# Graph attention layer, then batch-normalised graph convolution, both with residuals

A Trainium2 kernel in raw Bass, and a series of changes to it. Each change is traced through the code, then its result is given.

The kernel takes eight batches in turn, each as 16 tiles of 128 rows of the transposed adjacency. For each tile Scalar writes a Relu into one of four `scores` buffers, Vector completes the leaky score and takes the row maximum, Scalar exponentiates, Pool scales `h` by the reciprocal sum, and PE accumulates into `acc0`; odd tiles after the first batch are split into high and low parts. Between these matmuls PE runs `layer1` of the preceding batch into `acc1`, which frees adjacency slots that SP refills. After the last batch the batch-norm statistics are combined and the stored `y` and `xp` are read back for the output. Every order between engines comes from counting semaphores, most of whose targets are computed from the batch number and the tile or chunk.

## The reference

~~~python
import numpy as np
import jax
import jax.numpy as jnp
def _softmax(x, axis=-1):
    return jax.nn.softmax(x, axis=axis)
def _gelu(x):
    return jax.nn.gelu(x, approximate=True)
def _silu(x):
    return jax.nn.silu(x)
def _sigmoid(x):
    return jax.nn.sigmoid(x)
def _layernorm(x, axis=-1, eps=1e-05):
    m = jnp.mean(x, axis=axis, keepdims=True)
    v = jnp.var(x, axis=axis, keepdims=True)
    return (x - m) / jnp.sqrt(v + eps)
def _scatter_add(tgt, idx, src, axis=0):
    return tgt.at[idx].add(src)
def _segment_sum(src, seg, n):
    return jax.ops.segment_sum(src, seg, n)
kernel_name = 'mk_adj_seq_d2_adj_r2_4c0839'
def setup_inputs(seed: int=0):
    np.random.seed(seed)
    _w = jnp.asarray
    def _rec_inputs():
        import jax
        import jax.numpy as jnp
        _gk = jax.random.key(seed)
        x = -0.0005207 + 1.001 * jax.random.normal(jax.random.fold_in(_gk, 1), (8, 2048, 128), jnp.float32)
        _a = jax.random.bernoulli(jax.random.fold_in(_gk, 2), 0.000976562, (8, 2048, 2048))
        _a = jnp.logical_or(_a, jnp.swapaxes(_a, -1, -2))
        _a = jnp.logical_or(_a, jnp.eye(2048, dtype=bool))
        _af = _a.astype(jnp.float32)
        _af = _af * jax.random.uniform(jax.random.fold_in(_gk, 3), (8, 2048, 2048), jnp.float32, 0.05, 1)
        adj = _af
        return (x, adj)
    x, adj = _rec_inputs()
    def _L0_gnn_setup():
        import jax, jax.numpy as jnp
        import numpy as np
        ALPHA = 0.2
        key = jax.random.key(seed)
        ks = jax.random.split(key, 6)
        B, N, F_IN, F_OUT = (4, 2048, 128, 128)
        return {'input': jax.random.normal(ks[0], (B, N, F_IN), dtype=jnp.float32), 'adj': jax.random.uniform(ks[1], (B, N, N), dtype=jnp.float32), 'W': jax.random.normal(ks[2], (F_IN, F_OUT), dtype=jnp.float32) * (np.sqrt(2.0) / np.sqrt(F_IN)), 'a1': jax.random.normal(ks[3], (F_OUT, 1), dtype=jnp.float32) * 0.1, 'a2': jax.random.normal(ks[4], (F_OUT, 1), dtype=jnp.float32) * 0.1, 'bias': jax.random.normal(ks[5], (N, F_OUT), dtype=jnp.float32) * 0.02}
    _L0_gnn_all = _L0_gnn_setup()
    _L0_gnn_in = {k: v for k, v in _L0_gnn_all.items() if k in ('W', 'a1', 'a2', 'bias')}
    del _L0_gnn_all
    def _L1_gnn_setup():
        import jax, jax.numpy as jnp
        import numpy as np
        BN_EPS = 1e-05
        key = jax.random.key(seed)
        k1, k2, k3, k4 = jax.random.split(key, 4)
        B, N, F = (4, 2048, 128)
        x = jax.random.normal(k1, (B, N, F), dtype=jnp.float32)
        adj = jax.random.uniform(k2, (B, N, N), dtype=jnp.float32)
        W = jax.random.normal(k3, (F, F), dtype=jnp.float32) * (1.0 / np.sqrt(F))
        b = jax.random.normal(k4, (F,), dtype=jnp.float32) * 0.01
        gamma = jnp.ones((F,), dtype=jnp.float32)
        beta = jnp.zeros((F,), dtype=jnp.float32)
        return {'x': x, 'adj': adj, 'W': W, 'b': b, 'gamma': gamma, 'beta': beta}
    _L1_gnn_all = _L1_gnn_setup()
    _L1_gnn_in = {k: v for k, v in _L1_gnn_all.items() if k in ('W', 'b', 'gamma', 'beta')}
    del _L1_gnn_all
    return {'x': x, 'adj': adj, 'L0_gnn_W': _L0_gnn_in['W'], 'L0_gnn_a1': _L0_gnn_in['a1'], 'L0_gnn_a2': _L0_gnn_in['a2'], 'L0_gnn_bias': _L0_gnn_in['bias'], 'L1_gnn_W': _L1_gnn_in['W'], 'L1_gnn_b': _L1_gnn_in['b'], 'L1_gnn_gamma': _L1_gnn_in['gamma'], 'L1_gnn_beta': _L1_gnn_in['beta']}
def reference(x, adj, L0_gnn_W, L0_gnn_a1, L0_gnn_a2, L0_gnn_bias, L1_gnn_W, L1_gnn_b, L1_gnn_gamma, L1_gnn_beta):
    import jax
    import jax.numpy as jnp
    def _L0_gnn_ref(input, adj, W, a1, a2, bias):
        import jax, jax.numpy as jnp
        import numpy as np
        ALPHA = 0.2
        h = jnp.einsum('bnf,fo->bno', input, W)
        f1 = h @ a1
        f2 = h @ a2
        e = f1 + jnp.swapaxes(f2, 1, 2)
        e = jnp.where(e >= 0, e, ALPHA * e)
        attention = jax.nn.softmax(adj * e, axis=1)
        h_prime = jnp.einsum('bij,bjo->bio', attention, h) + bias[None, :, :]
        return h_prime + input
    def _L1_gnn_ref(x, adj, W, b, gamma, beta):
        import jax, jax.numpy as jnp
        import numpy as np
        BN_EPS = 1e-05
        support = jnp.einsum('bnd,df->bnf', x, W) + b
        y = jnp.einsum('bnm,bmf->bnf', adj, support)
        mean = jnp.mean(y, axis=(0, 1))
        var = jnp.mean(jnp.square(y - mean), axis=(0, 1))
        y = (y - mean) * jax.lax.rsqrt(var + BN_EPS) * gamma + beta
        y = jax.nn.relu(y)
        return y + x
    x = _L0_gnn_ref(x, adj, L0_gnn_W, L0_gnn_a1, L0_gnn_a2, L0_gnn_bias)
    x = _L1_gnn_ref(x, adj, L1_gnn_W, L1_gnn_b, L1_gnn_gamma, L1_gnn_beta)
    return x
_drawn_inputs = setup_inputs
def setup_inputs(seed=0):
    import zlib
    import numpy as np
    out = dict(_drawn_inputs(seed))
    spreads = {'L1_gnn_gamma': (1.0, 0.2), 'L1_gnn_beta': (0.0, 0.1)}
    factors = {'L0_gnn_bias': 2.853, 'L1_gnn_b': 8.0}
    for name, (base, spread) in spreads.items():
        noise = np.random.default_rng([zlib.crc32(name.encode()), seed]).standard_normal(out[name].shape)
        drawn = base * np.exp(spread * noise) if base else spread * noise
        out[name] = jnp.asarray(drawn.astype(out[name].dtype))
    for name, factor in factors.items():
        out[name] = (out[name] * factor).astype(out[name].dtype)
    return out
~~~

## The kernel

This version passes the check below.

~~~python
from contextlib import ExitStack
import concourse.bass as bass
from concourse import mybir
F32 = mybir.dt.float32
F32R = mybir.dt.float32r
ALU = mybir.AluOpType
ACT = mybir.ActivationFunctionType
ALPHA = 0.2
BN_EPS = 1e-5
P = 128
FA1, FA2, FB2 = 2, 0, 1
SCRATCH = 1024
class Batch:
    def __init__(self, n, half, par):
        self.n, self.half, self.par = n, half, par
    def next(self):
        return Batch(self.n + 1, self.half if self.par == 0 else self.half + 1, 1 - self.par)
    def prev(self):
        return Batch(self.n - 1, self.half if self.par == 1 else self.half - 1, 1 - self.par)
def build(nc, adjT, xT, biasT, W, WT, a12, W1, b1, gamma, beta, outT):
    B, F, N = xT.shape
    NT = N // P
    CH = 512
    NC = N // CH
    TC = CH // P
    PRE = 2
    SLOTS = NT + PRE
    ER = 4
    SPLIT = [1, 3, 5, 7, 9, 11, 13, 15]
    WHOLE = [t for t in range(NT) if t not in SPLIT]
    NS = NC * len(SPLIT)
    SIGMA = list(range(PRE, NT - 2)) + [1, NT - 2, NT - 1, 0]
    assert NT % ER == 0 and len(SPLIT) % 2 == 0 and NT - 1 in SPLIT and 0 in WHOLE
    assert F == P and B == 8 and NT == 16 and sorted(SIGMA) == list(range(NT))
    def slot_of(par, t):
        return NT + t if (par and t < PRE) else t
    X_STAGE = {0: slot_of(1, 0), 1: slot_of(1, 1), **{b: NT + 1 - b for b in range(2, B)}}
    STAGED = set(X_STAGE.values())
    with ExitStack() as ctx:
        def sb(name, shape, dt=F32):
            return ctx.enter_context(nc.sbuf_tensor(name, shape, dt))
        def sb_two_types(name, name_r, shape):
            place = -(-nc.sbuf_base // 32) * 32
            tensor = sb(name, shape)
            return tensor, nc.alloc_sbuf_tensor_at(name_r, shape, F32R, offset=place)
        def sem(name):
            return ctx.enter_context(nc.semaphore(name))
        f1_rows = nc.dram_tensor("f1_rows", [B, N], F32, kind="Internal").ap()
        xp_dram = nc.dram_tensor("xp_dram", [B, P, N], F32, kind="Internal").ap()
        y_dram = nc.dram_tensor("y_dram", [B, P, N], F32, kind="Internal").ap()
        slots = [sb(f"adj_slot{s}", [P, N]) for s in range(SLOTS)]
        scores, exp_lo = zip(*[sb_two_types(f"scores{e}", f"exp_lo{e}", [P, N]) for e in range(ER)])
        f1_all = [sb("f1_even", [P, N]), sb("f1_odd", [P, N])]
        region = [sb("region_even", [P, N]), sb("region_odd", [P, N])]
        exp_hi = [sb(f"exp_hi{c}", [P, CH], F32R) for c in range(NC)]
        hz, hz_lo = zip(*[sb_two_types(f"hz{e}", f"hz_lo{e}", [P, P]) for e in range(ER)])
        hz_hi = [sb(f"hz_hi{e}", [P, P], F32R) for e in range(2)]
        w_sb = sb("w_sb", [P, P])
        w1_sb = sb("w1_sb", [P, P])
        b1_sb = sb("b1_sb", [P, P])
        a12_sb = sb("a12_sb", [P, 2])
        wa_sb = sb("wa_sb", [P, 3])
        f12 = sb("f12", [P, B, NT, 2])
        mx = sb("mx", [P, ER])
        neg_mx = sb("neg_mx", [P, ER])
        zsum = sb("zsum", [P, ER])
        rz = sb("rz", [P, ER])
        stats = sb("stats", [P, B, NC, 6])
        mv = sb("mv", [P, 2])
        gb = sb("gb", [P, 2])
        eps = sb("eps", [P, 1])
        bn = sb("bn", [P, 4])
        wt_sb = scores[ER - 1][:, 0:P]
        ident = region[1][:, 0:P]
        f1_row = region[1][0:(B - 1) * NT, P:2 * P]
        wa1_cols = region[1][:, 2 * P:3 * P]
        fa1 = region[1][:, 3 * P:3 * P + (B - 1) * NT]
        acc0 = [ctx.enter_context(nc.psum_tensor(f"acc0_{c}", [P, CH], F32)) for c in range(NC)]
        acc1 = [ctx.enter_context(nc.psum_tensor(f"acc1_{c}", [P, CH], F32)) for c in range(NC)]
        slot_loaded = [sem(f"slot_loaded{s}") for s in range(SLOTS)]
        wt_loaded, w_loaded, w1_loaded = sem("wt_loaded"), sem("w_loaded"), sem("w1_loaded")
        a12_loaded, b1_loaded = sem("a12_loaded"), sem("b1_loaded")
        bias_loaded = [sem(f"bias_loaded{c}") for c in range(NC)]
        gb_loaded = sem("gb_loaded")
        f1_stored, f1_loaded = sem("f1_stored"), [sem("f1_loaded_even"), sem("f1_loaded_odd")]
        x_loaded = [sem(f"x_loaded{c}") for c in range(NC)]
        xp_stored = [sem(f"xp_stored{c}") for c in range(NC)]
        y_stored = [sem(f"y_stored{c}") for c in range(NC)]
        out_stored = sem("out_stored")
        wa_mm, f1_mm, f_mm, f_turned = sem("wa_mm"), sem("f1_mm"), sem("f_mm"), sem("f_turned")
        h_mm, sup_mm = sem("h_mm"), sem("sup_mm")
        whole_used = sem("whole_used")
        split_used = sem("split_used")
        l1_tile, l1_chunk = sem("l1_tile"), sem("l1_chunk")
        f1_out = sem("f1_out")
        hi_done, lo_done = sem("hi_done"), sem("lo_done")
        relu_out, exp_done = sem("relu_out"), sem("exp_done")
        h_out, y_out, sqrt_done, relu_done = sem("h_out"), sem("y_out"), sem("sqrt_done"), sem("relu_done")
        wa_out, f_out, row_out = sem("wa_out"), sem("f_out"), sem("row_out")
        leaky_done, score_begun = sem("leaky_done"), sem("score_begun")
        max_done, neg_done, rz_done = sem("max_done"), sem("neg_done"), sem("rz_done")
        xp_done, sup_out, stats_done = sem("xp_done"), sem("sup_out"), sem("stats_done")
        eps_set, mv_done, bn_done, sum_done = sem("eps_set"), sem("mv_done"), sem("bn_done"), sem("sum_done")
        hz_scaled = sem("hz_scaled")
        ident_set, hz_done, xb_done = sem("ident_set"), sem("hz_done"), sem("xb_done")
        def cols(c):
            return slice(c * CH, (c + 1) * CH)
        def tile_cols(t):
            return slice(t * P, (t + 1) * P)
        def adj_value(bt, t):
            if t == 0:
                return 16 * (bt.half + 1 + bt.par)
            if t < PRE:
                return 16 * (bt.n + 1)
            return 16 * (bt.n + 1 + (t in STAGED))
        def chunk_count(bt, t, c):
            return NS * bt.n + NC * SPLIT.index(t) + c + 1
        def wait_l0(eng, bt, t):
            if t in SPLIT:
                eng.wait_ge(split_used, chunk_count(bt, t, NC - 1))
            else:
                eng.wait_ge(whole_used, len(WHOLE) * bt.n + WHOLE.index(t) + 1)
        def wait_l1(eng, bt, k):
            if k == NT - 1:
                eng.wait_ge(l1_chunk, NC * (bt.n + 1))
            else:
                eng.wait_ge(l1_tile, (NT - 1) * bt.n + k + 1)
        def wait_ring(eng, bt, t):
            if t >= ER:
                wait_l0(eng, bt, t - ER)
            elif not is_first(bt):
                wait_l0(eng, bt.prev(), t - ER + NT)
        def is_first(bt):
            return isinstance(bt.n, int) and bt.n == 0
        def is_last(bt):
            return isinstance(bt.n, int) and bt.n == B - 1
        def steps(eng, step):
            step(Batch(0, 0, 0))
            with eng.Fori(0, (B - 2) // 2) as i:
                step(Batch(2 * i + 1, i, 1))
                step(Batch(2 * i + 2, i + 1, 0))
            step(Batch(B - 1, (B - 1) // 2, 1))
        loads = [(y_dram, b, "y") for b in range(B - 1)]
        order = [x for b in range(B - 1) for x in (("y", b), ("xp", b))] + [("xp", B - 1)]
        places = list(range(PRE)) + [slot_of(1, t) for t in SIGMA]
        home = dict(zip(order, places))
        earlier = {s: 0 for s in range(SLOTS)}
        for b in range(B):
            for t in range(NT):
                earlier[slot_of(b % 2, t)] += 1
        for s in STAGED:
            earlier[s] += 1
        for b in range(2, B):
            earlier[slot_of(b % 2, 1)] += 1
        block = ctx.enter_context(nc.Block())
        @block.sync
        def _(sp):
            def load_adj(bt, t):
                s = slot_of(bt.par, t)
                sp.dma_start(slots[s][:, :], adjT[bt.n, tile_cols(t), :]).then_inc(slot_loaded[s], 16)
            def load_x(b, s):
                sp.dma_start(slots[s][:, :], xT[b]).then_inc(slot_loaded[s], 16)
            def load_residual(bt, c):
                sp.wait_ge(hz_done, NT * bt.n + TC * (c + 1))
                sp.dma_start(region[bt.par][:, cols(c)], xT[bt.n][:, cols(c)]).then_inc(x_loaded[c], 16)
            def load_bias(bt):
                sp.wait_ge(leaky_done, NT * (bt.n + 1))
                for c in range(NC):
                    sp.dma_start(f1_all[bt.par][:, cols(c)], biasT[:, cols(c)]).then_inc(bias_loaded[c], 16)
            def store_xp(bt):
                for c in range(NC):
                    sp.wait_ge(xp_done, NC * bt.n + c + 1)
                    sp.dma_start(xp_dram[bt.n][:, cols(c)], region[bt.par][:, cols(c)]).then_inc(xp_stored[c], 16)
            def step(bt):
                nx = bt.next()
                if is_first(bt):
                    for k in range(NT):
                        if k + 1 >= NT:
                            continue
                        t = k + 1
                        if t > 2:
                            sp.wait_ge(relu_out, t - 1)
                        if t < B:
                            load_x(t, X_STAGE[t])
                        if t in STAGED:
                            sp.wait_ge(f_mm, NT + 1 - t + 1)
                        load_adj(bt, t)
                    sp.wait_ge(h_mm, NC)
                    load_adj(nx, 0)
                    for c in range(NC - 1):
                        load_residual(bt, c)
                    load_bias(bt)
                    load_residual(bt, NC - 1)
                else:
                    pv = bt.prev()
                    for k, t in enumerate(SIGMA):
                        wait_l1(sp, pv, k)
                        if t >= PRE:
                            load_adj(bt, t)
                        elif not is_last(bt):
                            if t == 1:
                                load_x(nx.n, slot_of(nx.par, 1))
                            else:
                                load_adj(nx, 0)
                        if k == 7:
                            load_residual(bt, 0)
                        if k == 11:
                            load_residual(bt, 1)
                        if k == 13:
                            load_bias(bt)
                        if k == 14:
                            load_residual(bt, 2)
                    load_residual(bt, 3)
                    for c in range(NC):
                        sp.wait_ge(y_out, NC * pv.n + c + 1)
                        sp.dma_start(y_dram[pv.n][:, cols(c)], region[pv.par][:, cols(c)]).then_inc(y_stored[c], 16)
                store_xp(bt)
                if not is_last(bt):
                    sp.wait_ge(h_mm, NC * (nx.n + 1))
                    load_adj(nx, 1)
            sp.dma_start(wt_sb[:, :], WT).then_inc(wt_loaded, 16)
            sp.dma_start(a12_sb[:, :], a12).then_inc(a12_loaded, 16)
            load_x(0, X_STAGE[0])
            sp.dma_start(w_sb[:, :], W).then_inc(w_loaded, 16)
            load_adj(Batch(0, 0, 0), 0)
            sp.dma_start(w1_sb[:, :], W1).then_inc(w1_loaded, 16)
            sp.dma_start(b1_sb[:, :], b1.partition_broadcast(P)).then_inc(b1_loaded, 16)
            sp.dma_start(gb[:, 0:1], gamma).then_inc(gb_loaded, 16)
            sp.dma_start(gb[:, 1:2], beta).then_inc(gb_loaded, 16)
            steps(sp, step)
            for c in range(NC):
                sp.wait_ge(y_stored[c], 16 * (B - 1))
                sp.wait_ge(xp_stored[c], 16 * B)
            for n, (what, b) in enumerate(order):
                if n >= PRE:
                    wait_l1(sp, Batch(B - 1, (B - 1) // 2, 1), n - PRE)
                s = home[what, b]
                src = y_dram if what == "y" else xp_dram
                sp.dma_start(slots[s][:, :], src[b]).then_inc(slot_loaded[s], 16)
            for b in [B - 1, *range(B - 1)]:
                n = 0 if b == B - 1 else b + 1
                sp.wait_ge(sum_done, n + 1)
                sp.dma_start(outT[b], slots[home["xp", b]][:, :]).then_inc(out_stored, 16)
            sp.wait_ge(out_stored, 16 * B)
        @block.tensor
        def _(pe):
            def f_columns(b):
                pe.wait_ge(slot_loaded[X_STAGE[b]], 16)
                if b > 0:
                    pe.wait_ge(f_out, b)
                for t in range(NT):
                    mm = pe.matmul(acc1[0][:, 3 * t:3 * t + 3], slots[X_STAGE[b]][:, tile_cols(t)], wa_sb[:, :],
                                   start=True, stop=True)
                mm.then_inc(f_mm, 1)
            def turn_f1():
                pe.wait_ge(f_out, B)
                pe.wait_ge(ident_set, 2)
                pe.transpose(acc1[1][0:(B - 1) * NT, 0:P], fa1, ident[:, :]).then_inc(f_turned, 1)
            def make_h(bt, x, banks, c):
                if not isinstance(bt.n, int) or bt.n >= 2:
                    pe.wait_ge(y_out, NC * (bt.n - 2) + c + 1)
                for q in range(TC):
                    mm = pe.matmul(banks[c][:, tile_cols(q)], x[:, tile_cols(TC * c + q)], w_sb[:, :],
                                   start=True, stop=True)
                mm.then_inc(h_mm, 1)
            def wait_acc0(bt, t, c):
                if t == 0 and is_first(bt):
                    pe.wait_ge(h_out, c + 1)
                elif t == 0:
                    pe.wait_ge(sup_out, NC * (bt.n - 1) + c + 1)
            def layer0(bt, t):
                e = t % ER
                pe.wait_ge(exp_done, NT * bt.n + t + 1)
                pe.wait_ge(hz_done, NT * bt.n + t + 1)
                for c in range(NC):
                    wait_acc0(bt, t, c)
                    mm = pe.matmul(acc0[c][:, :], hz[e][:, :], scores[e][:, cols(c)],
                                   start=(t == 0), stop=(t == NT - 1))
                    if t in SPLIT:
                        mm.then_inc(split_used, 1)
                if t in WHOLE:
                    mm.then_inc(whole_used, 1)
            def layer0_split(bt, t):
                e, m = t % ER, SPLIT.index(t)
                pe.wait_ge(hz_done, NT * bt.n + t + 1)
                for c in range(NC):
                    pe.wait_ge(lo_done, chunk_count(bt.prev(), t, c))
                    pe.matmul(acc0[c][:, :], hz_lo[e][:, :], exp_hi[c][:, :], start=False, stop=False)
                    pe.matmul(acc0[c][:, :], hz_hi[m % 2][:, :], exp_hi[c][:, :], start=False, stop=False)
                    pe.matmul(acc0[c][:, :], hz_hi[m % 2][:, :], exp_lo[e][:, cols(c)], start=False,
                              stop=(t == NT - 1)).then_inc(split_used, 1)
            def make_support(bt, c):
                pe.wait_ge(xp_done, NC * bt.n + c + 1)
                for q in range(TC):
                    mm = pe.matmul(acc0[c][:, tile_cols(q)], region[bt.par][:, tile_cols(TC * c + q)], w1_sb[:, :],
                                   start=True, stop=True)
                mm.then_inc(sup_mm, 1)
            def layer1(bt, k, last=False):
                t = SIGMA[k]
                if k == 0 or t % TC == 0:
                    pe.wait_ge(sup_out, NC * bt.n + t // TC + 1)
                for c in range(NC):
                    if k == 0 and not last:
                        pe.wait_ge(h_out, NC * (bt.n + 1) + c + 1)
                    elif k == 0:
                        pe.wait_ge(y_out, NC * (bt.n - 1) + c + 1)
                    mm = pe.matmul(acc1[c][:, :], region[bt.par][:, tile_cols(t)],
                                   slots[slot_of(bt.par, t)][:, cols(c)], start=(k == 0), stop=(k == NT - 1))
                    if k == NT - 1:
                        mm.then_inc(l1_chunk, 1)
                if k < NT - 1:
                    mm.then_inc(l1_tile, 1)
            def step(bt):
                nx = bt.next()
                ahead = 0
                for t in range(NT):
                    if is_first(bt):
                        if t + 1 < B:
                            f_columns(t + 1)
                    else:
                        while ahead < min(t + 2 if t >= 2 else t + 1, NT):
                            layer1(bt.prev(), ahead)
                            ahead += 1
                    if t in SPLIT and not is_first(bt):
                        layer0_split(bt, t)
                    else:
                        layer0(bt, t)
                    if is_first(bt) and t == B - 1:
                        turn_f1()
                if is_first(bt):
                    pe.wait_ge(row_out, 1)
                    pe.wait_ge(slot_loaded[X_STAGE[1]], 16)
                elif not is_last(bt):
                    pe.wait_ge(slot_loaded[slot_of(nx.par, 1)], 16 * nx.n)
                for c in range(NC):
                    if not is_last(bt):
                        make_h(nx, slots[slot_of(nx.par, 1)], acc1, c)
                    make_support(bt, c)
            pe.wait_ge(wt_loaded, 16)
            pe.wait_ge(a12_loaded, 16)
            pe.matmul(acc1[2][:, 0:2], wt_sb, a12_sb[:, :], start=True, stop=True).then_inc(wa_mm, 1)
            pe.wait_ge(slot_loaded[X_STAGE[0]], 16)
            pe.wait_ge(wa_out, 4)
            for c in range(NC):
                pe.matmul(acc0[c][:, :], wa1_cols, slots[X_STAGE[0]][:, cols(c)], start=True, stop=True)\
                    .then_inc(f1_mm, 1)
            f_columns(0)
            pe.wait_ge(w_loaded, 16)
            for c in range(NC):
                pe.wait_ge(f1_out, c + 1)
                make_h(Batch(0, 0, 0), slots[X_STAGE[0]], acc0, c)
            pe.wait_ge(w1_loaded, 16)
            steps(pe, step)
            for k in range(NT):
                layer1(Batch(B - 1, (B - 1) // 2, 1), k, last=True)
        @block.scalar
        def _(act):
            def store_f1():
                act.wait_ge(row_out, 1)
                act.dma_start(f1_rows[1:B].rearrange("b (t p) -> (b t) p", p=P), f1_row).then_inc(f1_stored, 16)
            def load_f1(bt):
                act.wait_ge(f1_stored, 16)
                if not (isinstance(bt.n, int) and bt.n < 2):
                    act.wait_ge(xb_done, NC * (bt.n - 1))
                act.dma_start(f1_all[bt.par][:, :], f1_rows[bt.n].partition_broadcast(P)).then_inc(f1_loaded[bt.par], 16)
            def positive_part(bt, t):
                if t == 0 and not is_first(bt):
                    act.wait_ge(f1_loaded[bt.par], 16 * (bt.half + bt.par))
                if t == 0 and is_first(bt):
                    act.wait_ge(f_out, 1)
                wait_ring(act, bt, t)
                act.activation(scores[t % ER][:, :], f1_all[bt.par][:, :], ACT.Relu, scale=(1 - ALPHA) / ALPHA,
                               bias=f12[:, bt.n, t, FB2:FB2 + 1]).then_inc(relu_out, 1)
            def exp(bt, t):
                e = t % ER
                act.wait_ge(neg_done, NT * bt.n + t + 1)
                act.activation(scores[e][:, :], scores[e][:, :], ACT.Exp, bias=neg_mx[:, e:e + 1],
                               accum_out=zsum[:, e:e + 1]).then_inc(exp_done, 1)
            def exp_high(bt, t):
                e, m = t % ER, SPLIT.index(t)
                act.wait_ge(exp_done, NT * bt.n + t + 1)
                for c in range(NC):
                    act.wait_ge(split_used, NS * bt.n + NC * (m - 1) + c + 1)
                    act.copy(exp_hi[c][:, :], scores[e][:, cols(c)]).then_inc(hi_done, 1)
            def h_from_psum(bt, banks):
                for c in range(NC):
                    act.wait_ge(h_mm, NC * bt.n + c + 1)
                    if not isinstance(bt.n, int) or bt.n >= 2:
                        act.wait_ge(y_stored[c], 16 * (bt.n - 1))
                        act.wait_ge(stats_done, NC * (bt.n - 2) + c + 1)
                    elif bt.n == 1 and c == 0:
                        act.wait_ge(f1_stored, 16)
                    act.copy(region[bt.par][:, cols(c)], banks[c][:, :]).then_inc(h_out, 1)
            def y_from_psum(bt):
                wait_l1(act, bt, NT - 1)
                for c in range(NC):
                    act.copy(region[bt.par][:, cols(c)], acc1[c][:, :]).then_inc(y_out, 1)
            def step(bt):
                nx = bt.next()
                for t in range(NT):
                    exp(bt, t)
                    if t in SPLIT and not is_first(bt):
                        exp_high(bt, t)
                    if t + 2 < NT:
                        positive_part(bt, t + 2)
                    if is_first(bt) and t == B + 2:
                        store_f1()
                    if t == NT - 4 and not is_last(bt):
                        load_f1(nx)
                if not is_last(bt):
                    positive_part(nx, 0)
                if not is_first(bt):
                    y_from_psum(bt.prev())
                if not is_last(bt):
                    positive_part(nx, 1)
                    h_from_psum(nx, acc1)
            first = Batch(0, 0, 0)
            for c in range(NC):
                act.wait_ge(f1_mm, c + 1)
                act.copy(f1_all[0][:, cols(c)], acc0[c][:, :]).then_inc(f1_out, 1)
            act.wait_ge(f1_out, NC)
            positive_part(first, 0)
            positive_part(first, 1)
            h_from_psum(first, acc0)
            steps(act, step)
            y_from_psum(Batch(B - 1, (B - 1) // 2, 1))
            act.wait_ge(mv_done, 1)
            act.wait_ge(eps_set, 1)
            act.activation(bn[:, 0:1], mv[:, 1:2], ACT.Sqrt, bias=eps[:, 0:1]).then_inc(sqrt_done, 1)
            act.wait_ge(bn_done, 4)
            for b in [B - 1, *range(B - 1)]:
                if b == B - 1:
                    y = region[b % 2]
                else:
                    s = home["y", b]
                    act.wait_ge(slot_loaded[s], 16 * (earlier[s] + 1))
                    y = slots[s]
                act.activation(y[:, :], y[:, :], ACT.Relu, scale=bn[:, 2:3], bias=bn[:, 3:4]).then_inc(relu_done, 1)
        @block.vector
        def _(dve):
            def f_from_psum(b):
                dve.wait_ge(f_mm, b + 1)
                f = acc1[0][:, 0:3 * NT].rearrange("p (t k) -> p t k", k=3)
                if b > 0:
                    dve.tensor_copy(fa1[:, (b - 1) * NT:b * NT], f[:, :, FA1])
                dve.tensor_copy(f12[:, b, :, :], f[:, :, 0:2]).then_inc(f_out, 1)
            def rows_from_psum():
                dve.wait_ge(f_turned, 1)
                dve.tensor_copy(f1_row, acc1[1][0:(B - 1) * NT, 0:P]).then_inc(row_out, 1)
            def leaky(bt, t):
                e = t % ER
                dve.wait_ge(relu_out, NT * bt.n + t + 1)
                dve.scalar_tensor_tensor(out=scores[e][:, :], in0=scores[e][:, :], scalar=f12[:, bt.n, t, FA2:FA2 + 1],
                                         in1=f1_all[bt.par][:, :], op0=ALU.add, op1=ALU.add).then_inc(leaky_done, 1)
            def score(bt, t):
                e, s = t % ER, slot_of(bt.par, t)
                dve.wait_ge(leaky_done, NT * bt.n + t + 1)
                dve.wait_ge(slot_loaded[s], adj_value(bt, t))
                dve.sem_inc(score_begun, 1)
                dve.tensor_tensor_reduce(scores[e][:, :], scores[e][:, :], slots[s][:, :], 1.0, NEG_BIG,
                                         ALU.mult, ALU.max, mx[:, e:e + 1]).then_inc(max_done, 1)
                dve.wait_ge(max_done, NT * bt.n + t + 1)
                dve.tensor_scalar(neg_mx[:, e:e + 1], mx[:, e:e + 1], -1.0, None, ALU.mult).then_inc(neg_done, 1)
            def recip(bt, t):
                e = t % ER
                dve.wait_ge(exp_done, NT * bt.n + t + 1)
                wait_hz(bt, t)
                dve.reciprocal(rz[:, e:e + 1], zsum[:, e:e + 1]).then_inc(rz_done, 1)
            def wait_hz(bt, t):
                if not (is_first(bt) and t < ER):
                    dve.wait_ge(hz_done, NT * bt.n + t - ER + 1)
            def exp_low(bt, t):
                e, m = t % ER, SPLIT.index(t)
                for c in range(NC):
                    dve.wait_ge(hi_done, chunk_count(bt.prev(), t, c))
                    dve.tensor_tensor(exp_lo[e][:, cols(c)], scores[e][:, cols(c)], exp_hi[c][:, :].bitcast(F32),
                                      ALU.subtract).then_inc(lo_done, 1)
            def y_stats(bt):
                for c in range(NC):
                    dve.wait_ge(y_out, NC * bt.n + c + 1)
                    dve.bn_stats(stats[:, bt.n, c, :], region[bt.par][:, cols(c)]).then_inc(stats_done, 1)
            def make_xp(bt, c):
                dve.wait_ge(split_used, chunk_count(bt, NT - 1, c))
                dve.wait_ge(xb_done, NC * bt.n + c + 1)
                dve.tensor_tensor(region[bt.par][:, cols(c)], acc0[c][:, :], region[bt.par][:, cols(c)],
                                  ALU.add).then_inc(xp_done, 1)
            def support_from_psum(bt, c):
                dve.wait_ge(sup_mm, NC * bt.n + c + 1)
                dve.wait_ge(xp_stored[c], 16 * (bt.n + 1))
                dve.tensor_tensor(region[bt.par][:, cols(c)].rearrange("p (t f) -> p t f", f=P),
                                  acc0[c][:, :].rearrange("p (t f) -> p t f", f=P),
                                  b1_sb[:, :].unsqueeze(1).to_broadcast([P, TC, P]), ALU.add).then_inc(sup_out, 1)
            def step(bt):
                nx = bt.next()
                for t in range(NT):
                    if t + 1 < NT:
                        leaky(bt, t + 1)
                    if t > 1 or (t == 1 and is_first(bt)):
                        recip(bt, t - 1)
                    if t - 1 in SPLIT and not is_first(bt):
                        exp_low(bt, t - 1)
                    if t > 0 or is_first(bt):
                        score(bt, t)
                    if is_first(bt) and 1 <= t < B:
                        f_from_psum(t)
                    if is_first(bt) and t == B + 1:
                        rows_from_psum()
                if not is_last(bt):
                    leaky(nx, 0)
                recip(bt, NT - 1)
                if not is_first(bt):
                    exp_low(bt, NT - 1)
                if not is_first(bt):
                    y_stats(bt.prev())
                for c in range(NC):
                    make_xp(bt, c)
                if not is_last(bt):
                    score(nx, 0)
                for c in range(NC):
                    support_from_psum(bt, c)
                if not is_last(bt):
                    recip(nx, 0)
            dve.memset(eps[:, :], BN_EPS).then_inc(eps_set, 1)
            dve.wait_ge(wa_mm, 1)
            dve.tensor_scalar(wa_sb[:, FA1:FA1 + 1], acc1[2][:, 0:1], ALPHA, None, ALU.mult).then_inc(wa_out, 1)
            dve.tensor_scalar(wa_sb[:, FA2:FA2 + 1], acc1[2][:, 1:2], ALPHA, None, ALU.mult).then_inc(wa_out, 1)
            dve.tensor_scalar(wa_sb[:, FB2:FB2 + 1], acc1[2][:, 1:2], 1 - ALPHA, None, ALU.mult).then_inc(wa_out, 1)
            dve.wait_ge(wa_out, 3)
            dve.tensor_copy(wa1_cols, wa_sb[:, FA1:FA1 + 1].to_broadcast([P, P])).then_inc(wa_out, 1)
            f_from_psum(0)
            dve.wait_ge(b1_loaded, 16)
            leaky(Batch(0, 0, 0), 0)
            steps(dve, step)
            y_stats(Batch(B - 1, (B - 1) // 2, 1))
            dve.wait_ge(stats_done, NC * B)
            dve.bn_aggr(mv[:, :], stats[:, :, :, :].rearrange("p b c s -> p (b c s)")).then_inc(mv_done, 1)
            dve.wait_ge(gb_loaded, 32)
            dve.wait_ge(sqrt_done, 1)
            dve.reciprocal(bn[:, 1:2], bn[:, 0:1]).then_inc(bn_done, 1)
            dve.wait_ge(bn_done, 1)
            dve.tensor_tensor(bn[:, 2:3], gb[:, 0:1], bn[:, 1:2], ALU.mult).then_inc(bn_done, 1)
            dve.wait_ge(bn_done, 2)
            dve.tensor_tensor(bn[:, 0:1], mv[:, 0:1], bn[:, 2:3], ALU.mult).then_inc(bn_done, 1)
            dve.wait_ge(bn_done, 3)
            dve.tensor_tensor(bn[:, 3:4], gb[:, 1:2], bn[:, 0:1], ALU.subtract).then_inc(bn_done, 1)
            for n, b in enumerate([B - 1, *range(B - 1)]):
                s = home["xp", b]
                y = region[b % 2] if b == B - 1 else slots[home["y", b]]
                dve.wait_ge(slot_loaded[s], 16 * (earlier[s] + 1))
                dve.wait_ge(relu_done, n + 1)
                dve.tensor_tensor(slots[s][:, :], slots[s][:, :], y[:, :], ALU.add).then_inc(sum_done, 1)
        @block.gpsimd
        def _(pool):
            def scale_h(bt, t):
                e = t % ER
                pool.wait_ge(rz_done, NT * bt.n + t + 1)
                if t % TC == 0:
                    pool.wait_ge(h_out, NC * bt.n + t // TC + 1)
                wait_ring(pool, bt, t)
                scaled = pool.tensor_tensor(hz[e][:, :], region[bt.par][:, tile_cols(t)],
                                            rz[:, e:e + 1].to_broadcast([P, P]), ALU.mult)
                if t in WHOLE or is_first(bt):
                    scaled.then_inc(hz_done, 1)
                    return
                scaled.then_inc(hz_scaled, 1)
                m = SPLIT.index(t)
                pool.wait_ge(split_used, NS * bt.n + NC * (m - 1))
                pool.tensor_tensor(hz_hi[m % 2][:, :], region[bt.par][:, tile_cols(t)],
                                   rz[:, e:e + 1].to_broadcast([P, P]), ALU.mult).then_inc(hz_scaled, 1)
                pool.wait_ge(hz_scaled, 2 * (len(SPLIT) * (bt.n - 1) + m + 1))
                pool.tensor_tensor(hz_lo[e][:, :], hz[e][:, :], hz_hi[m % 2][:, :].bitcast(F32),
                                   ALU.subtract).then_inc(hz_done, 1)
            def add_bias(bt, c):
                pool.wait_ge(x_loaded[c], 16 * (bt.n + 1))
                pool.wait_ge(bias_loaded[c], 16 * (bt.n + 1))
                pool.tensor_tensor(region[bt.par][:, cols(c)], region[bt.par][:, cols(c)],
                                   f1_all[bt.par][:, cols(c)], ALU.add).then_inc(xb_done, 1)
            def step(bt):
                for t in range(NT):
                    scale_h(bt, t)
                    if t == NT - 2 and not is_first(bt):
                        add_bias(bt, 0)
                        add_bias(bt, 1)
                for c in range(0 if is_first(bt) else 2, NC):
                    add_bias(bt, c)
            pool.memset(ident[:, :], 0.0).then_inc(ident_set, 1)
            pool.wait_ge(ident_set, 1)
            pool.affine_select(out=ident[:, :], in_=ident[:, :], compare_op=ALU.not_equal, fill=1.0,
                               base=0, pattern=[[-1, P]], channel_multiplier=1).then_inc(ident_set, 1)
            steps(pool, step)
NEG_BIG = -3.4028234663852886e38
def kernel(x, adj, L0_gnn_W, L0_gnn_a1, L0_gnn_a2, L0_gnn_bias, L1_gnn_W, L1_gnn_b, L1_gnn_gamma, L1_gnn_beta):
    import numpy as np
    import concourse.bacc as bacc
    from concourse.bass_utils import run_bass_kernel_spmd
    def lay(a):
        return np.ascontiguousarray(a)
    x, adj, W = np.asarray(x), np.asarray(adj), np.asarray(L0_gnn_W)
    arrays = {
        "adjT": lay(adj.transpose(0, 2, 1)),
        "xT": lay(x.transpose(0, 2, 1)),
        "biasT": lay(np.asarray(L0_gnn_bias).T),
        "W": lay(W),
        "WT": lay(W.T),
        "a12": lay(np.concatenate([np.asarray(L0_gnn_a1), np.asarray(L0_gnn_a2)], axis=1)),
        "W1": lay(L1_gnn_W),
        "b1": lay(L1_gnn_b),
        "gamma": lay(np.asarray(L1_gnn_gamma).reshape(-1, 1)),
        "beta": lay(np.asarray(L1_gnn_beta).reshape(-1, 1)),
    }
    nc = bacc.Bacc("TRN2", target_bir_lowering=False, num_devices=1, dynamic_dma_scratch_size=SCRATCH)
    args = [nc.dram_tensor(name, a.shape, F32, kind="ExternalInput").ap() for name, a in arrays.items()]
    out = nc.dram_tensor("outT", arrays["xT"].shape, F32, kind="ExternalOutput").ap()
    build(nc, *args, out)
    r = run_bass_kernel_spmd(nc, [arrays], core_ids=[0])
    return np.ascontiguousarray(np.asarray(r.results[0]["outT"]).transpose(0, 2, 1))
~~~

## The check

Each version is built for the chip and then run in the instruction-level simulator with its race detector on. The run must end, and the outputs must be finite and agree with the reference within bounds. A version can fail by a data race (a PSUM bank conflict among them), a semaphore race, a deadlock, NaN or inf, wrong values, a read of memory that it has not written, or a refusal by the build. The simulator fills memory that was never written with NaN and refuses most reads of bytes that still belong to an earlier tile.

## Change 1, to the kernel above

~~~diff
--- before.py
+++ after.py
@@ -25,6 +25,7 @@
     TC = CH // P
     PRE = 2
     SLOTS = NT + PRE
+    LEAD = 3
     ER = 4
     SPLIT = [1, 3, 5, 7, 9, 11, 13, 15]
     WHOLE = [t for t in range(NT) if t not in SPLIT]
@@ -94,11 +95,11 @@
         l1_tile, l1_chunk = sem("l1_tile"), sem("l1_chunk")
         f1_out = sem("f1_out")
         hi_done, lo_done = sem("hi_done"), sem("lo_done")
-        relu_out, exp_done = sem("relu_out"), sem("exp_done")
+        relu_out, neg_done, exp_done = sem("relu_out"), sem("neg_done"), sem("exp_done")
         h_out, y_out, sqrt_done, relu_done = sem("h_out"), sem("y_out"), sem("sqrt_done"), sem("relu_done")
         wa_out, f_out, row_out = sem("wa_out"), sem("f_out"), sem("row_out")
         leaky_done, score_begun = sem("leaky_done"), sem("score_begun")
-        max_done, neg_done, rz_done = sem("max_done"), sem("neg_done"), sem("rz_done")
+        max_done, rz_done = sem("max_done"), sem("rz_done")
         xp_done, sup_out, stats_done = sem("xp_done"), sem("sup_out"), sem("stats_done")
         eps_set, mv_done, bn_done, sum_done = sem("eps_set"), sem("mv_done"), sem("bn_done"), sem("sum_done")
         hz_scaled = sem("hz_scaled")
@@ -206,10 +207,10 @@
                             load_residual(bt, 0)
                         if k == 11:
                             load_residual(bt, 1)
-                        if k == 13:
-                            load_bias(bt)
                         if k == 14:
                             load_residual(bt, 2)
+                        if k == 14:
+                            load_bias(bt)
                     load_residual(bt, 3)
                     for c in range(NC):
                         sp.wait_ge(y_out, NC * pv.n + c + 1)
@@ -318,7 +319,7 @@
                         if t + 1 < B:
                             f_columns(t + 1)
                     else:
-                        while ahead < min(t + 2 if t >= 2 else t + 1, NT):
+                        while ahead < min(t + (LEAD if t > 0 else LEAD - 1), NT):
                             layer1(bt.prev(), ahead)
                             ahead += 1
                     if t in SPLIT and not is_first(bt):
@@ -373,6 +374,8 @@
                                bias=f12[:, bt.n, t, FB2:FB2 + 1]).then_inc(relu_out, 1)
             def exp(bt, t):
                 e = t % ER
+                act.wait_ge(max_done, NT * bt.n + t + 1)
+                act.mul(neg_mx[:, e:e + 1], mx[:, e:e + 1], -1.0).then_inc(neg_done, 1)
                 act.wait_ge(neg_done, NT * bt.n + t + 1)
                 act.activation(scores[e][:, :], scores[e][:, :], ACT.Exp, bias=neg_mx[:, e:e + 1],
                                accum_out=zsum[:, e:e + 1]).then_inc(exp_done, 1)
@@ -399,16 +402,16 @@
                 nx = bt.next()
                 for t in range(NT):
                     exp(bt, t)
+                    if t + 2 < NT:
+                        positive_part(bt, t + 2)
+                    elif t + 2 == NT and not is_last(bt):
+                        positive_part(nx, 0)
                     if t in SPLIT and not is_first(bt):
                         exp_high(bt, t)
-                    if t + 2 < NT:
-                        positive_part(bt, t + 2)
                     if is_first(bt) and t == B + 2:
                         store_f1()
                     if t == NT - 4 and not is_last(bt):
                         load_f1(nx)
-                if not is_last(bt):
-                    positive_part(nx, 0)
                 if not is_first(bt):
                     y_from_psum(bt.prev())
                 if not is_last(bt):
@@ -459,8 +462,6 @@
                 dve.sem_inc(score_begun, 1)
                 dve.tensor_tensor_reduce(scores[e][:, :], scores[e][:, :], slots[s][:, :], 1.0, NEG_BIG,
                                          ALU.mult, ALU.max, mx[:, e:e + 1]).then_inc(max_done, 1)
-                dve.wait_ge(max_done, NT * bt.n + t + 1)
-                dve.tensor_scalar(neg_mx[:, e:e + 1], mx[:, e:e + 1], -1.0, None, ALU.mult).then_inc(neg_done, 1)
             def recip(bt, t):
                 e = t % ER
                 dve.wait_ge(exp_done, NT * bt.n + t + 1)
@@ -493,21 +494,20 @@
             def step(bt):
                 nx = bt.next()
                 for t in range(NT):
+                    if t > 0 or is_first(bt):
+                        score(bt, t)
+                    if t - 1 in SPLIT and not is_first(bt):
+                        exp_low(bt, t - 1)
                     if t + 1 < NT:
                         leaky(bt, t + 1)
-                    if t > 1 or (t == 1 and is_first(bt)):
-                        recip(bt, t - 1)
-                    if t - 1 in SPLIT and not is_first(bt):
-                        exp_low(bt, t - 1)
+                    elif not is_last(bt):
+                        leaky(nx, 0)
                     if t > 0 or is_first(bt):
-                        score(bt, t)
+                        recip(bt, t)
                     if is_first(bt) and 1 <= t < B:
                         f_from_psum(t)
                     if is_first(bt) and t == B + 1:
                         rows_from_psum()
-                if not is_last(bt):
-                    leaky(nx, 0)
-                recip(bt, NT - 1)
                 if not is_first(bt):
                     exp_low(bt, NT - 1)
                 if not is_first(bt):
~~~

It moves the negation of `mx` from Vector to Scalar, reorders `score`, `exp_low`, `leaky`, `recip`, `positive_part` and `exp_high`, sets the `layer1` lookahead by `LEAD`, and issues `load_bias` later. Two things are to be checked: whether `mx` and `neg_mx` columns are rewritten only after their last readers, and whether the new order of waits across the engines contains no cycle.

`score` on Vector writes column `e` of `mx` and raises `max_done`. `exp` on Scalar waits for `NT * bt.n + t + 1`, writes column `e` of `neg_mx`, waits on `neg_done`, runs Exp and raises `exp_done`. The column returns at tile t+4. Vector's `recip` of t waits for that `exp_done` and stands before `score` of t+4, so `mx` is rewritten after its reader. The next `act.mul` on the column waits for that score's `max_done`, so it follows the old Exp too.

Vector now runs `score` of t, `exp_low` of t-1, `leaky` of t+1, `recip` of t. `leaky` needs the Relu behind `exp` of t-1; `recip` needs `exp` of t, hence `score` of t. For odd t up to 13, `positive_part` of t+2 awaits the same final `split_used` count as `exp_high` of t. `exp_low` of t-1 needs `exp_high` of t-1, which awaits the split tile before it, whose `exp_low` Vector has already run.

Before layer 0 of t, PE has issued `layer1` through index t+2 (index 1 at t = 0), capped at 15, on waits met by the preceding step; the load for `score` of t needs index t-1 or less. `load_bias` follows the load of tile 15 and awaits `leaky` of 15, which needs tiles up to 14. No circle closes.

Verdict: it passes the check.

Result: the version passed the check.

## Change 2, to the kernel above

~~~diff
--- before.py
+++ after.py
@@ -407,8 +407,6 @@
                         store_f1()
                     if t == NT - 4 and not is_last(bt):
                         load_f1(nx)
-                if not is_last(bt):
-                    positive_part(nx, 0)
                 if not is_first(bt):
                     y_from_psum(bt.prev())
                 if not is_last(bt):
~~~

It removes the `positive_part(nx, 0)` call that follows the tile loop in the Scalar engine's `step`. Two things are to be checked: whether `relu_out` reaches each count that `leaky` waits for with the matching tile of `scores` written, and whether Scalar waits on `f1_loaded` before it reads the next batch's `f1_all`.

Scalar calls `positive_part` twice before `steps` and 14 times in the loop of batch 0, which brings `relu_out` to 16. After the loop only `positive_part(nx, 1)` is left, the 17th increment. `leaky(nx, 0)` waits for 16 + 0 + 1 = 17, so it is released by a Relu into `scores[1]`, while `scores[0]` still holds exponentials of tile 12. Count and tile no longer match.

`load_f1(nx)` is issued at t = `NT - 4` and fills `f1_all[nx.par]`, for batch 1 the buffer `f1_odd`. The kernel's only wait on `f1_loaded` stands in `positive_part` under `if t == 0 and not is_first(bt):`. The call with t = 1 skips it, and its `wait_ring` asks only for `split_used` 28, the last chunk of tile 13.

That Relu therefore reads `f1_odd` with nothing holding it until the DMA has landed. Issue from Scalar's own queue gives no order; the Trainium skill's page "DMA: Bandwidth & Descriptors" leaves that to the completion semaphore. This race precedes the first fault, because `leaky(nx, 0)` passes only on this Relu's increment.

Verdict: it fails with a data race.

Result: the version failed with a data race.

~~~text
RaceCondition: Single-core race (core 0)
READ(f1_odd) without proper synchronization with prior op WRITE(f1_odd) that updates f1_loaded_odd to 16, but this READ only waited on f1_loaded_odd >= 0. The prior op is SDMA packets on HWDGE queue of Activation (qActDynamicHW) engines 0,1,2,3,4,5,6,7,8,9,10,11,12,13,14,15 (#1 on engine 0).
Prior Instruction I-2289 : ACT DMACopy wait:S[f1_stored]>=16 out=[dt.float32@f1_odd_set:[[2048, 128], [1, 2048]]] in=[dt.float32@f1_rows_set+2048:[[0, 128], [1, 2048]]] queue=qActDynamicHW mode=Copy oob_is_err=True cce_op=AluOpType.bypass single_packet=False ant_dge_precooked=True  update:S[f1_loaded_odd]+=16
[cut]
~~~

## Change 3, to the kernel above

~~~diff
--- before.py
+++ after.py
@@ -26,6 +26,7 @@
     PRE = 2
     SLOTS = NT + PRE
     ER = 4
+    HB = CH // 2
     SPLIT = [1, 3, 5, 7, 9, 11, 13, 15]
     WHOLE = [t for t in range(NT) if t not in SPLIT]
     NS = NC * len(SPLIT)
@@ -52,6 +53,7 @@
         scores, exp_lo = zip(*[sb_two_types(f"scores{e}", f"exp_lo{e}", [P, N]) for e in range(ER)])
         f1_all = [sb("f1_even", [P, N]), sb("f1_odd", [P, N])]
         region = [sb("region_even", [P, N]), sb("region_odd", [P, N])]
+        bias_sb = sb("bias_sb", [P, HB])
         exp_hi = [sb(f"exp_hi{c}", [P, CH], F32R) for c in range(NC)]
         hz, hz_lo = zip(*[sb_two_types(f"hz{e}", f"hz_lo{e}", [P, P]) for e in range(ER)])
         hz_hi = [sb(f"hz_hi{e}", [P, P], F32R) for e in range(2)]
@@ -61,6 +63,7 @@
         a12_sb = sb("a12_sb", [P, 2])
         wa_sb = sb("wa_sb", [P, 3])
         f12 = sb("f12", [P, B, NT, 2])
+        fa1 = sb("fa1", [P, NT])
         mx = sb("mx", [P, ER])
         neg_mx = sb("neg_mx", [P, ER])
         zsum = sb("zsum", [P, ER])
~~~

It allocates two SBUF tensors, `bias_sb` of `HB` columns and `fa1` of `NT` columns, and leaves `SCRATCH` and all instructions as they are. Two things are to be checked: whether the name `fa1` used in `f_from_psum` and `turn_f1` denotes a view of `(B - 1) * NT` columns, and whether all SBUF tensors plus the scratch fit in a partition.

`fa1 = sb("fa1", [P, NT])` stands after `f12`, and further down the same function still assigns `fa1 = region[1][:, 3 * P:3 * P + (B - 1) * NT]`. `f_from_psum` and `turn_f1` look the name up when they run, after both assignments, so they would get the view of 7 × 16 = 112 columns. The name does no harm, but the first tensor stays allocated in the `ExitStack`.

In allocation order, per partition: slots, `scores`, `f1_all` and `region` take 26 × 8192 = 212992 B. `bias_sb` takes 1024, `exp_hi` 8192, and `hz`, `hz_hi`, `w_sb`, `w1_sb` and `b1_sb` 4608, which gives 226816. `a12_sb` and `wa_sb` add 20, `f12` 1024, the new `fa1` 64, and `mx`, `neg_mx`, `zsum` and `rz` 64, which gives 227988 before any rounding.

With `SCRATCH` still at 1024 the total is 229012 of the partition's 229376 B, so no more than 364 B are free. The next tensor, `stats`, needs 8 × 4 × 6 × 4 = 768 B. Rounding to 32 B only shrinks the gap. The allocation of `stats` cannot be placed, and the build stops there.

Verdict: the build refuses it.

Result: the version was refused by the build.

~~~text
AssertionError: ran out of SBUF while allocating tensor stats (dt.float32[128, 8, 4, 6]); need 768B, have 112B (base=229232, top=229344)
  line 617, in kernel: build(nc, *args, out)
  line 71, in build: stats = sb("stats", [P, B, NC, 6])
  line 42, in sb: return ctx.enter_context(nc.sbuf_tensor(name, shape, dt))
~~~
